# A change to a kernel

A Trainium2 kernel in raw Bass. Each change is traced through the code before it is run; then its result is given, and at the end why.

## The inputs

From the reference program:

~~~python
kernel_name = 'mk_gnn_preln_d1_gnn_r8_10062d'
_drawn_inputs = setup_inputs
def setup_inputs(seed: int=0):
    np.random.seed(seed)
    _w = jnp.asarray
    def _rec_inputs():
        import jax
        import jax.numpy as jnp
        _gk = jax.random.key(seed)
        x = -0.0003713 + 1 * jax.random.normal(jax.random.fold_in(_gk, 1), (6250, 256), jnp.float32)
        _s = jax.random.randint(jax.random.fold_in(_gk, 2), (50000,), 0, 6250, jnp.int32)
        _d = jax.random.randint(jax.random.fold_in(_gk, 3), (50000,), 0, 6250, jnp.int32)
        _loop = jnp.arange(6250, dtype=jnp.int32)
        src = jnp.concatenate([_s, _d, _loop])
        dst = jnp.concatenate([_d, _s, _loop])
        _o = jnp.argsort(dst, stable=True)
        src = src[_o]
        dst = dst[_o]
        edge_attr_96 = -4.21973e-05 + 0.999841 * jax.random.normal(jax.random.fold_in(_gk, 12), (106250, 96), jnp.float32)
        return (x, src, dst, edge_attr_96)
    x, src, dst, edge_attr_96 = _rec_inputs()
    def _L0_gnn_setup():
        import jax, jax.numpy as jnp
        import numpy as np
        N_NODES = 6250
        N_EDGES = 100000
        EDGE_F = 96
        NODE_F = 256
        GLOB_F = 64
        HIDDEN = 1024
        N_GRAPHS = 8
        MLP_IN = NODE_F + 3 * EDGE_F + GLOB_F
        key = jax.random.key(seed)
        ks = jax.random.split(key, 9)
        x = jax.random.normal(ks[0], (N_NODES, NODE_F), dtype=jnp.float32)
        edge_attr = jax.random.normal(ks[1], (N_EDGES, EDGE_F), dtype=jnp.float32)
        u = jax.random.normal(ks[2], (N_GRAPHS, GLOB_F), dtype=jnp.float32)
        W1 = jax.random.normal(ks[3], (MLP_IN, HIDDEN), dtype=jnp.float32) * (1.0 / np.sqrt(MLP_IN))
        b1 = jax.random.normal(ks[4], (HIDDEN,), dtype=jnp.float32) * 0.01
        W2 = jax.random.normal(ks[5], (HIDDEN, NODE_F), dtype=jnp.float32) * (1.0 / np.sqrt(HIDDEN))
        b2 = jax.random.normal(ks[6], (NODE_F,), dtype=jnp.float32) * 0.01
        edge_index = jax.random.randint(ks[7], (2, N_EDGES), 0, N_NODES, dtype=jnp.int64 if jax.config.jax_enable_x64 else jnp.int32)
        batch = jnp.sort(jax.random.randint(ks[8], (N_NODES,), 0, N_GRAPHS, dtype=jnp.int32))
        return {'x': x, 'edge_attr': edge_attr, 'u': u, 'W1': W1, 'b1': b1, 'W2': W2, 'b2': b2, 'edge_index': edge_index, 'batch': batch}
    _L0_gnn_all = _L0_gnn_setup()
    _L0_gnn_in = {k: v for k, v in _L0_gnn_all.items() if k in ('u', 'W1', 'b1', 'W2', 'b2')}
    del _L0_gnn_all
    return {'x': x, 'src': src, 'dst': dst, 'edge_attr_96': edge_attr_96, 'L0_gnn_u': _L0_gnn_in['u'], 'L0_gnn_W1': _L0_gnn_in['W1'], 'L0_gnn_b1': _L0_gnn_in['b1'], 'L0_gnn_W2': _L0_gnn_in['W2'], 'L0_gnn_b2': _L0_gnn_in['b2']}
def setup_inputs(seed=0):
    import zlib
    import numpy as np
    out = dict(_drawn_inputs(seed))
    spreads = {}
    factors = {'L0_gnn_b1': 8.0, 'L0_gnn_b2': 8.0}
    for name, (base, spread) in spreads.items():
        noise = np.random.default_rng([zlib.crc32(name.encode()), seed]).standard_normal(out[name].shape)
        drawn = base * np.exp(spread * noise) if base else spread * noise
        out[name] = jnp.asarray(drawn.astype(out[name].dtype))
    for name, factor in factors.items():
        out[name] = (out[name] * factor).astype(out[name].dtype)
    return out
~~~

## The kernel

This version passes the check below. Parts that the changes do not touch are left out, as marked.

~~~python
import itertools
import concourse.bass as bass
from concourse import mybir
P = 128
class Step:
    def __init__(self, const, coef=0, reg=None):
        self.const, self.coef, self.reg = const, coef, reg
    def __add__(self, n):
        return Step(self.const + n, self.coef, self.reg)
    def __sub__(self, n):
        return self + (-n)
    def __mul__(self, n):
# ... lines 13 to 20 left out
    def value(self):
        return self.const if not self.coef else self.reg * self.coef + self.const
def nth(count):
    if isinstance(count, Step):
        if count.coef:
            assert count.const > 0
            return count.value
        count = count.const
    return max(count, 0)
def gnn_block(nc, x, dst, edge, u, W1, b1, W2, b2, out):
    f32, f32r, i32 = mybir.dt.float32, mybir.dt.float32r, mybir.dt.int32
    ALU, ACT, AX = mybir.AluOpType, mybir.ActivationFunctionType, mybir.AxisListType
    N, D = x.shape
    NE, F = edge.shape
    G = u.shape[1]
    H = W1.shape[1]
    NT = -(-N // P)
    NTP = NT + 1
    BT = 4
    NB = -(-NT // BT)
    HC = H // P
    K = D + 3 * F
    assert K + G == W1.shape[0]
    KC = K // P
    KR = K - KC * P
    CAT = KC * P + 3 * KR
    NJ = 19
    CAPE = NJ * P
    WIN = 16
    XW = 8
    XR = 8
    ROW = 425
    NROW = NE // ROW
    assert NROW * ROW == NE
    LAST = N - (NT - 1) * P
    FMAX = 3.3895e38
    EPS = 1e-5
    sb = {}
    def sbuf(name, shape, dt=f32):
        sb[name] = nc.alloc_sbuf_tensor(name, shape, dt)
        return sb[name]
    w1h, w1l = sbuf("w1h", [P, KC, H], f32r), sbuf("w1l", [P, KC, H], f32r)
    w1r = sbuf("w1r", [3 * KR, H], f32r)
    w2h, w2l = sbuf("w2h", [P, HC, D], f32r), sbuf("w2l", [P, HC, D], f32r)
# ... lines 65 to 68 left out
    hf = [sbuf(f"hf{i}", [P, BT * P]) for i in range(2)]
    hh = [sbuf(f"hh{i}", [P, BT * P], f32r) for i in range(4)]
    hl = [sbuf(f"hl{i}", [P, BT * P], f32r) for i in range(4)]
    natn, ohn, elln = NJ * F, NJ * P, 2 * WIN * F
    work = sbuf("work", [P, 2 * (natn + ohn + elln)])
    natf = [work[:, i * natn:(i + 1) * natn] for i in range(2)]
    nat = [t.rearrange("p (j f) -> p j f", f=F) for t in natf]
    ohf = [work[:, 2 * natn + i * ohn:2 * natn + (i + 1) * ohn] for i in range(2)]
    onehot = [t.rearrange("p (j n) -> p j n", n=P) for t in ohf]
    ellf = [work[:, 2 * (natn + ohn) + i * elln:2 * (natn + ohn) + (i + 1) * elln] for i in range(2)]
# ... lines 79 to 94 stand in the diff
    stgi = [sbuf(f"stgi{i}", [P, 2], i32) for i in range(4)]
    ident = sbuf("ident", [P, P])
    iota = sbuf("iota", [P, P])
    e0row = sbuf("e0row", [1, NTP], i32)
    rawf = ohf
    scratch = sbuf("scratch", [P, 20 * NTP])
    cols = [scratch[:, i * NTP:(i + 1) * NTP] for i in range(20)]
    nid, cnt1, cnt2, rowi = cols[0], cols[1], cols[2], cols[3].bitcast(i32)
    rows = [natf[1][:, i * ROW:(i + 1) * ROW].bitcast(i32) for i in range(4)]
    hfw = [yc[:, :, :], yo[:, :, :]]
    small = cols[4:13]
    Dg = small[4]
    stats = scratch[:, 13 * NTP:13 * NTP + 6 * NT].rearrange("p (t s) -> p t s", s=6)
    mv = sbuf("mv", [P, NTP, 2])
    pid = sbuf("pid", [P, 1])
    shift = sbuf("shift", [NTP, NTP])
    ones = sbuf("ones", [1, P])
# ... lines 112 to 118 stand in the diff
    dm = sbuf("dm", [NTP, 8])
    xi, xif = sbuf("xi", [P, 1], i32), sbuf("xif", [P, 2])
    xw = scratch[:, 0:XW * F]
    gst = sbuf("gst", [P, 2, F])
    sumT, maxT = work[:, 0:NT * P], work[:, NT * P:2 * NT * P]
    eT = work[:, 2 * NT * P:2 * NT * P + ROW]
# ... lines 125 to 137 stand in the diff
    yps = [psum(f"yps{i}", [P, 2 * D]) for i in range(2)]
    tps, tpr = psum("tps", [P, BT * P]), psum("tpr", [P, BT * P])
    sps = [psum(f"sps{i}", [P, 512]) for i in range(2)]
    S = nc.alloc_semaphore
# ... lines 142 to 147 stand in the diff
    xs_used, e0_ready, setup_free = S("xs_used"), S("e0_ready"), S("setup_free")
    var_ready, std_ready = S("var_ready"), S("std_ready")
    ends_ready, et_ready, st_ready, dcol_ready = S("ends_ready"), S("et_ready"), S("st_ready"), S("dcol_ready")
    nat_in = [S(f"nat_in{i}") for i in range(2)]
    ndst_in = [S(f"ndst_in{i}") for i in range(4)]
    x_in = [S(f"x_in{i}") for i in range(2)]
    ell_in = [S(f"ell_in{i}") for i in range(2)]
# ... lines 155 to 162 stand in the diff
    pool_turn, sd_in, x_idx, x_in_w, x_red, x_used = (S(n) for n in ("pool_turn", "sd_in", "x_idx", "x_in_w", "x_red", "x_used"))
    flag_ready, g_in, g_used, g_upd, g_done, g_out, gc_in, gt_in, gt_used = (S(n) for n in
        ("flag_ready", "g_in", "g_used", "g_upd", "g_done", "g_out", "gc_in", "gt_in", "gt_used"))
    stored = rowbuf_in
    gathered = [16 * len(range(r, NTP, 4)) for r in range(4)]
    edge_rows = edge
    gsum = nc.dram_tensor("gsum", [NT * P, F], f32, kind="Internal").ap()
    gmax = nc.dram_tensor("gmax", [NT * P, F], f32, kind="Internal").ap()
    gcnt = nc.dram_tensor("gcnt", [1, NT * P], f32, kind="Internal").ap()
# ... lines 172 to 177 left out
    XG = 7
    XGF = NT // XG
    assert XGF * XG == NT
    xs = [ellf[i][:, 0:XG * D].rearrange("p (t d) -> p t d", d=D) for i in range(2)]
# ... lines 182 to 196 left out
    with nc.Block() as block:
        @block.sync
        def _(sp):
# ... lines 200 to 243 left out
            def body(T):
# ... lines 245 to 249 left out
                G = T + 1
                if is_tile(G):
                    with sp.If(general > 0):
                        sp.wait_ge(gt_used, nth(G))
                        n = P if (G.coef or G.const < NT - 1) else LAST
                        at = bass.ds(G.value * P, P) if G.coef else slice(G.const * P, G.const * P + n)
# ... lines 256 to 269 left out
        def _(pool):
            kw = dict(allow_small_or_imprecise_dtypes=True)
            pool.sem_inc(add_done, 1)
            pool.iota(iota[:, :], pattern=[[1, P]], base=0, channel_multiplier=0, **kw).then_inc(consts, 1)
            pool.iota(pid[:, :], pattern=[[1, 1]], base=0, channel_multiplier=1, **kw).then_inc(consts, 1)
            pool.iota(nid[:, :], pattern=[[P, NTP]], base=0, channel_multiplier=1, **kw).then_inc(consts, 1)
            pool.iota(iota16[:, :], pattern=[[1, WIN]], base=0, channel_multiplier=0, **kw).then_inc(consts, 1)
            pool.iota(tab[:, :, M_BASE], pattern=[[P, NTP]], base=0, channel_multiplier=0, **kw).then_inc(consts, 1)
            pool.memset(ones[:, :], 1.0).then_inc(consts, 1)
            pool.memset(sd[:, SC:SC + 1], N).then_inc(consts, 1)
            pool.memset(onesc[:, :], 1.0).then_inc(consts, 1)
# ... lines 281 to 296 stand in the diff
                    pool.tensor_copy(stgi[A % 4][:, :], tabi[:, bass.ds(at, 1), :]).then_inc(stg_done, 1)
                    pool.wait_ge(stg_done, nth(A * 2 + 2))
                    pool.sem_inc(pool_turn, 1)
                    for w in range(2):
# ... lines 301 to 308 stand in the diff
                            pool.wait_ge(x_used, before + q + 1)
                            pool.sem_inc(pool_turn, 1)
                            pool.drain()
                            pool.tensor_scalar(out=xif[:, 0:1], in0=xif[:, 0:1], scalar1=float(XW), scalar2=None, op0=ALU.add).then_inc(x_idx, 1)
                            pool.wait_ge(x_idx, (before + q) * 3 + 1)
                            pool.sem_inc(pool_turn, 1)
                            pool.tensor_scalar(out=xif[:, 1:2], in0=xif[:, 0:1], scalar1=g[:, M_E8:M_E8 + 1], scalar2=g[:, M_S:M_S + 1], op0=ALU.min, op1=ALU.max).then_inc(x_idx, 1)
                            pool.wait_ge(x_idx, (before + q) * 3 + 2)
                            pool.sem_inc(pool_turn, 1)
# ... lines 318 to 332 left out
                if is_tile(T):
# ... lines 334 to 336 left out
                    pool.tensor_tensor(out=xb[T % 8][:, :], in0=xin[T % 2][:, :], in1=cat[T % 2][:, 0:D], op=ALU.add).then_inc(xb_part, 1)
                    pool.wait_ge(xb_part, nth(T + 1))
                    pool.tensor_tensor(out=xb[T % 8][:, :], in0=xb[T % 8][:, :], in1=b2b[:, :], op=ALU.add).then_inc(xb_done, 1)
            pool.wait_ge(c_in, 64)
            steps(pool, body)
            for r in range(4):
                pool.wait_ge(stored[r], nth(16 * len(range(r, NT, 4)) + gathered[r]))
            for r in range(2):
# ... lines 345 to 351 stand in the diff
            act.wait_ge(r_in, 48)
            act.activation(w1r[:, :], natf[0][0:3 * KR, 0:H], ACT.Copy).then_inc(act_set, 1)
# ... lines 354 to 359 stand in the diff
            def relu(C):
                cols = columns(C)
# ... lines 362 to 364 left out
                act.activation(hf[C % 2][:, 0:cols], l1ps[C % 2][:, 0:cols], ACT.Relu, bias=b1e[:, m:m + 1]).then_inc(hi_done, 1)
                act.wait_ge(l2_done, nth(C - 3))
                act.activation(hh[C % 4][:, 0:cols], l1ps[C % 2][:, 0:cols], ACT.Relu, bias=b1e[:, m:m + 1]).then_inc(hi_done, 1)
            def body(T):
                C = (T - 4) * 2
# ... lines 370 to 376 left out
                A = T + 1
                if is_tile(A):
# ... lines 379 to 382 left out
                    act.activation(cat[A % 2][:, 0:D], xin[A % 2][:, :], ACT.Relu, bias=stg[A % 4][:, M_OFF:M_OFF + 1],
                                   scale=stg[A % 4][:, M_RSTD:M_RSTD + 1]).then_inc(h_done, 1)
# ... lines 385 to 402 left out
        def _(pe):
            pe.wait_ge(f_row, 1)
            pe.wait_ge(consts, 9)
            pe.matmul(tps[:, 0:NROW], ones[0:1, :], ff, start=True, stop=True).then_inc(f_ps, 1)
            pe.wait_ge(ends_ready, 1)
            pe.transpose(sps[0][0:NTP, 0:P], small[0][:, 0:NTP], ident[:, :]).then_inc(pe_set, 1)
            pe.wait_ge(et_ready, 1)
            pe.matmul(sps[1][0:NTP, 0:1], shift[:, :], et[:, P - 1:P], start=True, stop=True).then_inc(pe_set, 1)
            pe.matmul(l1ps[0][0:1, 0:NTP], et[:, P - 1:P], shift[:, :], start=True, stop=True).then_inc(pe_set, 1)
            pe.wait_ge(st_ready, 1)
            pe.transpose(l1ps[1][:, 0:NTP], st[:, :], ident[0:NTP, 0:NTP]).then_inc(pe_set, 1)
            pe.wait_ge(dcol_ready, 1)
# ... lines 415 to 420 stand in the diff
            for m in range(HC):
                last = pe.matmul(tpr[:, m:m + 1], w1u[:, m * P:(m + 1) * P], u0[:, :], start=True, stop=True)
            last.then_inc(pe_set, 1)
            pe.wait_ge(setup_free, 2)
# ... lines 425 to 434 left out
            def layer2(C):
# ... lines 436 to 439 left out
                for j in range(cols // P):
                    for ht, wt in ((hh, w2h), (hh, w2l), (hl, w2h)):
                        last = pe.matmul(yps[j // 2][:, (j % 2) * D:(j % 2 + 1) * D], ht[C % 4][:, j * P:(j + 1) * P], wt[:, m, :],
# ... lines 443 to 445 left out
            def body(T):
                C = (T - 4) * 2
# ... lines 448 to 465 left out
                A = T + 1
                if is_tile(A):
# ... lines 468 to 470 left out
                    for j in range(NJ):
                        last = pe.matmul(sps[A % 2][:, 0:F], onehot[A % 2][:, j, :], nat[A % 2][:, j, :], start=(j == 0), stop=(j == NJ - 1))
# ... lines 473 to 475 left out
        def _(dve):
# ... lines 477 to 483 left out
            V.tensor_scalar(out=small[1][:, 0:1], in0=pid[:, :], scalar1=1.0, scalar2=None, op0=ALU.add).then_inc(dve_set, 1)
            dve.wait_ge(dve_set, next(set_step))
            V.tensor_scalar(out=trisb[:, :], in0=iota[0:NTP, 0:NTP], scalar1=pid[0:NTP, 0:1], scalar2=None, op0=ALU.is_gt).then_inc(dve_set, 1)
            dve.wait_ge(dve_set, next(set_step))
            V.tensor_scalar(out=shift[:, :], in0=iota[0:NTP, 0:NTP], scalar1=small[1][0:NTP, 0:1], scalar2=None, op0=ALU.is_equal).then_inc(dve_set, 1)
            dve.wait_ge(dve_set, next(set_step))
            dve.wait_ge(f_in, 16)
            V.tensor_copy(ff, fi).then_inc(f_row, 1)
# ... lines 492 to 523 stand in the diff
            dve.wait_ge(et_ready, 1)
            V.tensor_copy(st[:, 1:P], et[:, 0:P - 1]).then_inc(dve_set, 1)
            dve.wait_ge(dve_set, next(set_step))
            dve.wait_ge(pe_set, 3)
            V.tensor_copy(st[:, 0:1], sps[1][0:NTP, 0:1]).then_inc(st_ready, 1)
            V.tensor_scalar(out=small[1][0:1, :], in0=l1ps[0][0:1, 0:NTP], scalar1=float(NE - CAPE), scalar2=None, op0=ALU.min).then_inc(dve_set, 1)
            dve.wait_ge(dve_set, next(set_step))
            V.tensor_copy(e0row[:, :], small[1][0:1, :]).then_inc(e0_ready, 1)
            dve.wait_ge(pe_set, 4)
            E, B = small[0], small[3]
            V.tensor_copy(B[:, :], l1ps[1][:, 0:NTP]).then_inc(dve_set, 1)
            dve.wait_ge(dve_set, next(set_step))
            V.tensor_tensor(out=Dg[:, :], in0=E[:, :], in1=B[:, :], op=ALU.subtract).then_inc(dcol_ready, 1)
            dve.wait_ge(dcol_ready, 1)
            dve.wait_ge(pe_set, 5)
            V.tensor_reduce(out=dm[:, 0:1], in_=sps[0][0:NTP, 0:P], axis=AX.X, op=ALU.max).then_inc(dve_set, 1)
            dve.wait_ge(dve_set, next(set_step))
            V.memset(dm[:, 1:2], 0.0).then_inc(dve_set, 1)
            dve.wait_ge(dve_set, next(set_step))
# ... lines 543 to 548 stand in the diff
            dve.wait_ge(dve_set, next(set_step))
            V.scalar_tensor_tensor(out=bad[0:NTP, 0:1], in0=dm[:, 0:1], scalar=float(2 * WIN + XR * XW), in1=dm[:, 3:4], op0=ALU.is_gt, op1=ALU.add).then_inc(dve_set, 1)
            dve.wait_ge(dve_set, next(set_step))
            dve.wait_ge(sd_in, 32)
            V.tensor_tensor(out=sbad[0:SR, :], in0=sd[0:SR, 0:SC], in1=sd[0:SR, 1:SC + 1], op=ALU.is_gt).then_inc(dve_set, 1)
            dve.wait_ge(dve_set, next(set_step))
            V.tensor_reduce(out=bad[0:SR, 1:2], in_=sbad[0:SR, :], axis=AX.X, op=ALU.max).then_inc(dcol_ready, 1)
# ... lines 556 to 561 stand in the diff
            dve.wait_ge(dve_set, next(set_step))
            V.tensor_tensor(out=bad[0:1, 0:1], in0=bad[0:1, 0:1], in1=bad[0:1, 1:2], op=ALU.add).then_inc(dve_set, 1)
            dve.wait_ge(dve_set, next(set_step))
            V.tensor_scalar(out=flag[:, :], in0=bad[0:1, 0:1], scalar1=0.5, scalar2=None, op0=ALU.is_gt).then_inc(flag_ready, 1)
            V.tensor_copy(tab[:, :, M_S], B[:, :]).then_inc(dve_set, 1)
            dve.wait_ge(dve_set, next(set_step))
            V.tensor_scalar(out=tab[:, :, M_E8], in0=E[:, :], scalar1=float(-XW), scalar2=None, op0=ALU.add).then_inc(dve_set, 1)
            dve.wait_ge(dve_set, next(set_step))
            V.tensor_scalar(out=tab[:, :, M_ANY], in0=Dg[:, :], scalar1=1.0, scalar2=None, op0=ALU.min).then_inc(dve_set, 1)
            dve.wait_ge(dve_set, next(set_step))
            V.tensor_scalar(out=small[5][:, :], in0=Dg[:, :], scalar1=1.0, scalar2=None, op0=ALU.max).then_inc(dve_set, 1)
# ... lines 573 to 608 stand in the diff
            dve.wait_ge(dve_set, next(set_step))
            V.tensor_tensor(out=a, in0=a, in1=v, op=ALU.mult).then_inc(dve_set, 1)
            dve.wait_ge(dve_set, next(set_step))
            V.tensor_scalar(out=a, in0=a, scalar1=-0.5, scalar2=1.5, op0=ALU.mult, op1=ALU.add).then_inc(dve_set, 1)
            dve.wait_ge(dve_set, next(set_step))
            V.memset(tab[:, NT:NTP, M_RSTD:M_OFF + 1], 0.0).then_inc(dve_set, 1)
            dve.wait_ge(dve_set, next(set_step))
            V.tensor_tensor(out=tab[:, 0:NT, M_RSTD], in0=r0, in1=a, op=ALU.mult).then_inc(dve_set, 1)
            dve.wait_ge(dve_set, next(set_step))
            V.scalar_tensor_tensor(out=tab[:, 0:NT, M_OFF], in0=mv[:, 0:NT, 0], scalar=-1.0, in1=tab[:, 0:NT, M_RSTD], op0=ALU.mult, op1=ALU.mult).then_inc(dve_set, 1)
            dve.wait_ge(dve_set, next(set_step))
# ... lines 620 to 632 stand in the diff
            with dve.If(general > 0):
                V.memset(sumT[0:F + 1, :], 0.0).then_inc(g_upd, 1)
                V.memset(maxT[0:F, :], -FMAX).then_inc(g_upd, 1)
                V.memset(eT[F:F + 1, :], 1.0).then_inc(g_upd, 1)
                with dve.Fori(0, NROW) as r:
                    dve.wait_ge(g_in, r * 32 + 32)
                    V.sem_inc(dve_turn, 1)
                    with dve.Fori(0, ROW) as j:
# ... lines 641 to 643 left out
                        V.tensor_tensor(out=maxT[0:F, bass.ds(n, 1)], in0=maxT[0:F, bass.ds(n, 1)], in1=eT[0:F, bass.ds(j, 1)], op=ALU.max)
                    V.drain()
                    V.sem_inc(g_used, 1)
                V.sem_inc(g_done, 1)
                dve.wait_ge(gc_in, 32)
                V.tensor_scalar(out=small[5][:, :], in0=tab[:, :, M_ANY], scalar1=1.0, scalar2=None, op0=ALU.max).then_inc(g_upd, 1)
                dve.wait_ge(g_upd, 4)
                V.reciprocal(tab[:, :, M_RCNT], small[5][:, :]).then_inc(g_upd, 1)
# ... lines 652 to 657 stand in the diff
                dve.wait_ge(l2_done, nth(C - 3))
                V.tensor_tensor(out=hl[C % 4][:, 0:cols], in0=hf[C % 2][:, 0:cols], in1=hh[C % 4][:, 0:cols], op=ALU.subtract).then_inc(lo_done, 1)
            def body(T):
                A = T + 2
                if is_tile(A):
                    dve.wait_ge(ndst_in[A % 4], nth((A // 4) * 16 + 16))
                    dve.wait_ge(stg_done, nth(A * 2 + 2))
                    dve.wait_ge(oh_done, nth(A))
                    V.tensor_scalar(out=dloc[:, :], in0=ndst[A % 4][:, :], scalar1=stg[A % 4][:, M_BASE:M_BASE + 1], scalar2=None, op0=ALU.subtract).then_inc(dloc_done, 1)
                    dve.wait_ge(dloc_done, nth(A + 1))
                    dve.wait_ge(sums_done, nth(A - 1))
                    V.tensor_tensor(out=onehot[A % 2][:, :, :], in0=iota[:, None, :].broadcast_to([P, NJ, P]),
                                    in1=dloc[:, :, None].broadcast_to([P, NJ, P]), op=ALU.is_equal).then_inc(oh_done, 1)
                M = T + 1
                e = ell[M % 2]
                s = stg[M % 4]
# ... lines 674 to 680 stand in the diff
                if is_tile(T):
                    b, k = (T // 4) % 2, T % 4
                    ks = slice(k * P, (k + 1) * P)
                    dve.wait_ge(hiT_done, nth(T * 2 + 2))
# ... lines 685 to 711 stand in the diff
                        dve.wait_ge(outs_done, nth(M + 1))
                        dve.wait_ge(gt_in, nth(M * 32 + 32))
                        c = cat[M % 2]
                        rc = s[:, M_RCNT:M_RCNT + 1]
                        V.tensor_copy(c[:, D:D + F], gst[:, 0, :])
                        V.tensor_scalar(out=c[:, D + F:D + 2 * F], in0=gst[:, 1, :], scalar1=s[:, M_ANY:M_ANY + 1], scalar2=None, op0=ALU.mult)
                        V.tensor_scalar(out=c[:, D + 2 * F:KC * P], in0=gst[:, 0, 0:F - KR], scalar1=rc, scalar2=None, op0=ALU.mult)
                        V.tensor_scalar(out=c[:, KC * P:CAT].rearrange("p (r k) -> p r k", k=KR), in0=gst[:, 0, None, F - KR:F].broadcast_to([P, 3, KR]),
# ... lines 720 to 743 left out
~~~

## The check

Each version is built for the chip and then run in the instruction-level simulator with its race detector on. The run must end, and the outputs must be finite and agree with the reference within bounds. A version can fail by a data race, a semaphore race, a deadlock, NaN or inf, wrong values, a read of memory that it has not written, or a refusal by the build. The simulator fills memory that was never written with NaN and refuses most reads of bytes that still belong to an earlier tile.

## Change 1, to the kernel above

~~~diff
--- before.py
+++ after.py
@@ -79,16 +79,15 @@
     ell = [t.rearrange("p (j f) -> p j f", f=F) for t in ellf]
     ndst = [sbuf(f"ndst{i}", [P, NJ], i32) for i in range(4)]
     dloc = sbuf("dloc", [P, NJ])
-    mx = sbuf("mx", [P, 2, F])
-    mx2 = sbuf("mx2", [P, F])
     mxx = sbuf("mxx", [P, F])
+    wmask = sbuf("wmask", [P, 2, WIN])
     cat = [sbuf(f"cat{i}", [P, CAT]) for i in range(2)]
     xin = [sbuf(f"xin{i}", [P, D]) for i in range(2)]
     xball = sbuf("xb", [P, 8 * D])
     xb = [xball[:, i * D:(i + 1) * D] for i in range(8)]
     yc = sbuf("yc", [P, 4, D])
     yo = sbuf("yo", [P, 4, D])
-    M_MASK, M_BOUND, M_ANY, M_RCNT, M_BASE, M_RSTD, M_OFF, M_S, M_E8, NM = 0, 16, 17, 18, 19, 20, 21, 22, 23, 24
+    M_B, M_XB, M_ANY, M_RCNT, M_BASE, M_RSTD, M_OFF, M_S, M_E8, M_LO, M_HI, NM = 0, 4, 5, 6, 7, 8, 9, 10, 11, 12, 14, 16
     tab = sbuf("tab", [P, NTP, NM])
     tabi = sbuf("tabi", [P, NTP, 2], i32)
     stg = [sbuf(f"stg{i}", [P, NM]) for i in range(4)]
@@ -112,7 +111,7 @@
     fi = yo[0:1, 0, 0:NROW].bitcast(i32)
     ff = yo[0:1, 1, 0:NROW]
     trisb = sbuf("tri", [NTP, NTP])
-    rcum = sbuf("rcum", [1, 2, NTP], i32)
+    rcum = sbuf("rcum", [1, 4, NTP], i32)
     flag = sbuf("flag", [1, 1], i32)
     onesc = sbuf("onesc", [P, 1])
     bad = sbuf("bad", [P, 2])
@@ -125,13 +124,13 @@
     gdst = work[0:1, 2 * NT * P + ROW:2 * NT * P + 2 * ROW].bitcast(i32)
     fb = hf[1][:, 0:NROW]
     et, st = sbuf("et", [NTP, P]), sbuf("st", [NTP, P])
-    m16 = [t.rearrange("p (t w) -> p t w", w=WIN) for t in
-           (natf[0][:, H:H + NTP * WIN], ellf[1][:, 7 * D:7 * D + NTP * WIN])]
     iota16 = sbuf("iota16", [P, WIN])
     u0 = sbuf("u0", [G, 1])
     w1u = ellf[0][0:G, 7 * D:7 * D + H]
     b1c = sbuf("b1c", [P, HC])
-    junk = [ellf[1][:, 7 * D + NTP * WIN:7 * D + NTP * WIN + ROW], hf[0][:, 0:ROW]]
+    junka = [sbuf(f"junka{i}", [P, ROW]) for i in range(2)]
+    nidh = sbuf("nidh", [P, NTP])
+    junk = [ellf[1][:, 7 * D:7 * D + ROW], hf[0][:, 0:ROW]]
     def psum(name, shape):
         return nc.alloc_psum_tensor(name, shape, f32)
     l1ps = [psum(f"l1ps{i}", [P, BT * P]) for i in range(2)]
@@ -142,6 +141,8 @@
     w_in, r_in, w2_in, c_in = S("w_in"), S("r_in"), S("w2_in"), S("c_in")
     consts, f_in, f_row, f_ps, f_sb = S("consts"), S("f_in"), S("f_row"), S("f_ps"), S("f_sb")
     cnt1_done, row_done, rowbuf_used = S("cnt1_done"), S("row_done"), S("rowbuf_used")
+    cnt1_act, rowbuf_act, nid_half = S("cnt1_act"), S("rowbuf_act"), S("nid_half")
+    rnd_in = S("rnd_in")
     rowbuf_in = [S(f"rows_or_stores{i}") for i in range(4)]
     dve_set, pe_set, act_set, pool_set = S("dve_set"), S("pe_set"), S("act_set"), S("pool_set")
     xs_in = [S(f"xs_in{i}") for i in range(2)]
@@ -155,8 +156,8 @@
     dloc_done, oh_done, sums_done, trans_done = S("dloc_done"), S("oh_done"), S("sums_done"), S("trans_done")
     l1_done, l2_done = S("l1_done"), S("l2_done")
     hi_done, lo_done, hiT_done, loT_done = S("hi_done"), S("lo_done"), S("hiT_done"), S("loT_done")
-    h_done, outs_done, masked, maxes, max2, out2_done = (S(n) for n in
-        ("h_done", "outs_done", "masked", "maxes", "max2", "out2_done"))
+    h_done, outs_done, masked, levels, max2, out2_done = (S(n) for n in
+        ("h_done", "outs_done", "masked", "levels", "max2", "out2_done"))
     stg_done, xb_part, xb_done, add_done, evac_done = (S(n) for n in
         ("stg_done", "xb_part", "xb_done", "add_done", "evac_done"))
     gmix, dve_turn = S("gmix"), S("dve_turn")
@@ -281,16 +282,26 @@
             pool.memset(bad[:, :], 0.0).then_inc(consts, 1)
             for t in range(NTP):
                 pool.wait_ge(row_done, nth(t // 10 + 1 if t % 10 == 0 else 0))
-                pool.wait_ge(rowbuf_used, nth(t - 3))
+                pool.wait_ge(rowbuf_act if t % 2 else rowbuf_used, nth((t - 4) // 2 + 1))
                 pool.indirect_dma_start(out=rows[t % 4], out_offset=None, in_=dst_row,
                                         in_offset=bass.IndirectOffsetOnAxis(ap=rowi[:, t:t + 1], axis=0)).then_inc(rowbuf_in[t % 4], 16)
+            for r in range(4):
+                pool.wait_ge(rowbuf_in[r], gathered[r])
+            pool.wait_ge(act_set, KC // 2 + 3)
+            for c in range(0, KC, 2):
+                pool.tensor_tensor(out=w1l[:, c:c + 2, :], in0=rawf[c // 2][:, 0:2 * H].rearrange("p (c h) -> p c h", h=H), in1=w1h[:, c:c + 2, :], op=ALU.subtract).then_inc(pool_set, 1)
+            pool.wait_ge(pool_set, KC // 2)
+            pool.tensor_tensor(out=w1r[KR:2 * KR, :], in0=natf[0][KR:2 * KR, 0:H], in1=w1r[KR:2 * KR, :], op=ALU.subtract).then_inc(pool_set, 1)
+            pool.wait_ge(pool_set, KC // 2 + 1)
+            for c in range(2):
+                pool.tensor_tensor(out=w2l[:, c * 4:(c + 1) * 4, :], in0=hfw[c], in1=w2h[:, c * 4:(c + 1) * 4, :], op=ALU.subtract).then_inc(pool_set, 1)
             pool.wait_ge(setup_free, 2)
             def body(T):
                 A = T + 2
                 if is_tile(A, NTP):
                     pool.wait_ge(outs_done, nth(A - 3))
                     pool.wait_ge(out2_done, nth(A - 3))
-                    pool.wait_ge(maxes, nth((A - 1) * 2))
+                    pool.wait_ge(gmix, nth(A - 1))
                     pool.sem_inc(pool_turn, 1)
                     at = A.value
                     pool.tensor_copy(stg[A % 4][:, :], tab[:, bass.ds(at, 1), :]).then_inc(stg_done, 1)
@@ -301,8 +312,8 @@
                         pool.indirect_dma_start(out=ellf[A % 2][:, w * WIN * F:(w + 1) * WIN * F], out_offset=None, in_=edge,
                                                 in_offset=bass.IndirectOffsetOnAxis(ap=stgi[A % 4][:, w:w + 1], axis=0)).then_inc(ell_in[A % 2], 16)
                     rounds = pool.value_load(rcum[0:1, 0, bass.ds(at, 1)], min_val=0, max_val=XR)
-                    before = pool.value_load(rcum[0:1, 1, bass.ds(at, 1)], min_val=0, max_val=XR * NTP)
                     with pool.If(rounds > 0):
+                        before = pool.value_load(rcum[0:1, 1, bass.ds(at, 1)], min_val=0, max_val=XR * NTP)
                         g = stg[A % 4]
                         pool.tensor_scalar(out=xif[:, 0:1], in0=g[:, M_S:M_S + 1], scalar1=float(WIN - XW), scalar2=None, op0=ALU.add).then_inc(pool_turn, 1)
                         with pool.Fori(0, rounds) as q:
@@ -345,7 +356,12 @@
                 pool.wait_ge(ell_in[r], nth(32 * len(range(r, NTP, 2))))
         @block.scalar
         def _(act):
-            n = 0
+            act.wait_ge(nid_half, 1)
+            act.wait_ge(f_ps, 1)
+            for t in range(1, NTP, 2):
+                act.wait_ge(cnt1_act, nth(t // 2 - 1))
+                act.activation(junka[t // 2 % 2][:, 0:NROW], tps[:, 0:NROW], ACT.Sign, bias=nidh[:, t:t + 1], scale=-1.0,
+                               accum_out=cnt1[:, t:t + 1]).then_inc(cnt1_act, 1)
             for c in range(0, KC, 2):
                 act.wait_ge(w_in, 8 * KC)
                 act.activation(w1h[:, c:c + 2, :], rawf[c // 2][:, 0:2 * H].rearrange("p (c h) -> p c h", h=H), ACT.Copy).then_inc(act_set, 1)
@@ -354,6 +370,13 @@
             act.wait_ge(w2_in, 32)
             for c in range(2):
                 act.activation(w2h[:, c * 4:(c + 1) * 4, :], hfw[c], ACT.Copy).then_inc(act_set, 1)
+            for t in range(1, NTP, 2):
+                act.wait_ge(rowbuf_in[t % 4], 16 * (t // 4 + 1))
+                act.wait_ge(rowbuf_act, nth(t // 2 - 1))
+                if t == 1:
+                    act.wait_ge(cnt1_act, NTP // 2)
+                act.activation(junka[t // 2 % 2][:, :], rows[t % 4], ACT.Sign, bias=nidh[:, t:t + 1], scale=-1.0,
+                               accum_out=cnt2[:, t:t + 1]).then_inc(rowbuf_act, 1)
             act.wait_ge(var_ready, 1)
             act.activation(small[7][:, 0:NT], small[8][:, 0:NT], ACT.Sqrt).then_inc(std_ready, 1)
             act.wait_ge(setup_free, 2)
@@ -415,6 +438,8 @@
             pe.transpose(sps[0][0:NTP, 0:P], Dg[:, :], ident[:, :]).then_inc(pe_set, 1)
             pe.wait_ge(dcol_ready, 2)
             pe.matmul(l1ps[0][0:1, 0:NTP], dm[:, 1:2], ident[0:NTP, 0:NTP], start=True, stop=True)
+            pe.matmul(l1ps[0][0:1, 64:64 + NTP], dm[:, 4:5], ident[0:NTP, 0:NTP], start=True, stop=True)
+            pe.matmul(l1ps[0][0:1, 128:128 + NTP], dm[:, 5:6], ident[0:NTP, 0:NTP], start=True, stop=True)
             pe.matmul(sps[1][0:1, 0:NTP], dm[:, 1:2], trisb[:, :], start=True, stop=True)
             pe.matmul(sps[0][0:1, 0:2], onesc[:, :], bad[:, :], start=True, stop=True).then_inc(pe_set, 1)
             pe.wait_ge(c_in, 64)
@@ -492,32 +517,49 @@
             dve.wait_ge(f_ps, 1)
             V.tensor_copy(fb, tps[:, 0:NROW]).then_inc(dve_set, 1)
             dve.wait_ge(dve_set, next(set_step))
+            V.tensor_scalar(out=nidh[:, :], in0=nid, scalar1=0.5, scalar2=None, op0=ALU.add).then_inc(nid_half, 1)
             for t in range(NTP):
-                dve.wait_ge(cnt1_done, nth(t - 1))
-                V.tensor_scalar(out=junk[t % 2][:, 0:NROW], in0=fb, scalar1=nid[:, t:t + 1], scalar2=0.0, op0=ALU.is_le, op1=ALU.add,
-                                accum_out=cnt1[:, t:t + 1]).then_inc(cnt1_done, 1)
+                if t % 2 == 0:
+                    dve.wait_ge(cnt1_done, nth(t // 2 - 1))
+                    V.tensor_scalar(out=junk[t // 2 % 2][:, 0:NROW], in0=fb, scalar1=nid[:, t:t + 1], scalar2=0.0, op0=ALU.is_le, op1=ALU.add,
+                                    accum_out=cnt1[:, t:t + 1]).then_inc(cnt1_done, 1)
                 if t % 10 == 9 or t == NTP - 1:
                     g = slice(t - t % 10, t + 1)
-                    dve.wait_ge(cnt1_done, nth(t + 1))
+                    odd = slice(t - t % 10 + 1, t + 1, 2)
+                    dve.wait_ge(cnt1_done, t // 2 + 1)
+                    dve.wait_ge(cnt1_act, (t + 1) // 2)
+                    V.tensor_scalar(out=cnt1[:, odd], in0=cnt1[:, odd], scalar1=0.5, scalar2=NROW / 2, op0=ALU.mult, op1=ALU.add).then_inc(dve_set, 1)
+                    dve.wait_ge(dve_set, next(set_step))
                     V.tensor_scalar(out=small[2][:, g], in0=cnt1[:, g], scalar1=1.0, scalar2=-1.0, op0=ALU.max, op1=ALU.add).then_inc(dve_set, 1)
                     dve.wait_ge(dve_set, next(set_step))
                     V.tensor_copy(rowi[:, g], small[2][:, g]).then_inc(row_done, 1)
-            def stats_of(t):
-                g = t // XG
-                if t % XG == 0:
-                    dve.wait_ge(xs_in[g % 2], nth(16 * (g // 2 + 1) + (16 if g == XGF - 1 else 0)))
-                V.bn_stats(out=stats[:, t, :], in_=xs[g % 2][:, t % XG, :]).then_inc(xs_used, 1)
-                dve.wait_ge(xs_used, nth(t + 1))
-                V.bn_aggr(out=mv[:, t, :], in_=stats[:, t, :]).then_inc(dve_set, 1)
-                dve.wait_ge(dve_set, next(set_step))
+            done = 0
+            steps_before = next(set_step)
+            V.sem_inc(dve_set, 1)
             for t in range(NTP):
-                dve.wait_ge(rowbuf_in[t % 4], nth(16 * (t // 4 + 1)))
-                dve.wait_ge(rowbuf_used, nth(t - 1))
-                V.tensor_scalar(out=junk[t % 2], in0=rows[t % 4], scalar1=nid[:, t:t + 1], scalar2=0.0, op0=ALU.is_le, op1=ALU.add,
-                                accum_out=cnt2[:, t:t + 1]).then_inc(rowbuf_used, 1)
-                if t < NT:
-                    stats_of(t)
-            dve.wait_ge(rowbuf_used, NTP)
+                if t % 2 == 0:
+                    dve.wait_ge(rowbuf_in[t % 4], 16 * (t // 4 + 1))
+                    dve.wait_ge(rowbuf_used, nth(t // 2 - 1))
+                    V.tensor_scalar(out=junk[t // 2 % 2], in0=rows[t % 4], scalar1=nid[:, t:t + 1], scalar2=0.0, op0=ALU.is_le, op1=ALU.add,
+                                    accum_out=cnt2[:, t:t + 1]).then_inc(rowbuf_used, 1)
+                while done < min(NT, (t + 1) * NT // (NTP - 8)):
+                    g = done // XG
+                    if done % XG == 0:
+                        dve.wait_ge(xs_in[g % 2], 16 * (g // 2 + 1) + (16 if g == XGF - 1 else 0))
+                    V.bn_stats(out=stats[:, done, :], in_=xs[g % 2][:, done % XG, :]).then_inc(xs_used, 1)
+                    done += 1
+                    if done % XG == 0:
+                        dve.wait_ge(xs_used, done)
+                        for q in range(done - XG, done):
+                            V.bn_aggr(out=mv[:, q, :], in_=stats[:, q, :]).then_inc(dve_set, 1)
+                            next(set_step)
+                if t == NTP - 7:
+                    dve.wait_ge(dve_set, XG * XGF + steps_before)
+                    V.tensor_scalar(out=small[8][:, 0:NT], in0=mv[:, 0:NT, 1], scalar1=EPS, scalar2=None, op0=ALU.add).then_inc(var_ready, 1)
+            dve.wait_ge(rowbuf_used, (NTP + 1) // 2)
+            dve.wait_ge(rowbuf_act, NTP // 2)
+            V.tensor_scalar(out=cnt2[:, 1::2], in0=cnt2[:, 1::2], scalar1=0.5, scalar2=ROW / 2, op0=ALU.mult, op1=ALU.add).then_inc(dve_set, 1)
+            dve.wait_ge(dve_set, next(set_step))
             V.scalar_tensor_tensor(out=small[0][:, :], in0=small[2][:, :], scalar=float(ROW), in1=cnt2[:, :], op0=ALU.mult, op1=ALU.add).then_inc(ends_ready, 1)
             dve.wait_ge(pe_set, 1)
             V.tensor_copy(et[:, :], sps[0][0:NTP, 0:P]).then_inc(et_ready, 1)
@@ -543,6 +585,10 @@
             for q in range(XR):
                 V.scalar_tensor_tensor(out=dm[:, 1:2], in0=dm[:, 0:1], scalar=float(2 * WIN + q * XW), in1=dm[:, 1:2], op0=ALU.is_gt, op1=ALU.add).then_inc(dve_set, 1)
                 dve.wait_ge(dve_set, next(set_step))
+            V.tensor_scalar(out=dm[:, 4:5], in0=et[:, P - 1:P], scalar1=float(NE - WIN), scalar2=None, op0=ALU.is_gt).then_inc(dve_set, 1)
+            dve.wait_ge(dve_set, next(set_step))
+            V.tensor_tensor(out=dm[:, 5:6], in0=dm[:, 1:2], in1=dm[:, 4:5], op=ALU.add).then_inc(dve_set, 1)
+            dve.wait_ge(dve_set, next(set_step))
             V.tensor_scalar(out=dm[:, 2:3], in0=st[:, 0:1], scalar1=float(NE - CAPE), scalar2=float(CAPE), op0=ALU.min, op1=ALU.add).then_inc(dve_set, 1)
             dve.wait_ge(dve_set, next(set_step))
             V.tensor_tensor(out=dm[:, 3:4], in0=et[:, P - 1:P], in1=dm[:, 2:3], op=ALU.is_gt).then_inc(dve_set, 1)
@@ -556,6 +602,10 @@
             dve.wait_ge(pe_set, 6)
             V.tensor_copy(rcum[:, 0, :], l1ps[0][0:1, 0:NTP]).then_inc(dve_set, 1)
             dve.wait_ge(dve_set, next(set_step))
+            V.tensor_copy(rcum[:, 2, :], l1ps[0][0:1, 64:64 + NTP]).then_inc(dve_set, 1)
+            dve.wait_ge(dve_set, next(set_step))
+            V.tensor_copy(rcum[:, 3, :], l1ps[0][0:1, 128:128 + NTP]).then_inc(dve_set, 1)
+            dve.wait_ge(dve_set, next(set_step))
             V.tensor_copy(rcum[:, 1, :], sps[1][0:1, 0:NTP]).then_inc(dve_set, 1)
             dve.wait_ge(dve_set, next(set_step))
             V.tensor_copy(bad[0:1, :], sps[0][0:1, 0:2]).then_inc(dve_set, 1)
@@ -573,36 +623,50 @@
             dve.wait_ge(dve_set, next(set_step))
             V.reciprocal(tab[:, :, M_RCNT], small[5][:, :]).then_inc(dve_set, 1)
             dve.wait_ge(dve_set, next(set_step))
-            V.tensor_scalar(out=small[5][:, :], in0=Dg[:, :], scalar1=float(WIN), scalar2=2.0, op0=ALU.is_ge, op1=ALU.mult).then_inc(dve_set, 1)
-            dve.wait_ge(dve_set, next(set_step))
-            V.tensor_scalar(out=tab[:, :, M_BOUND], in0=small[5][:, :], scalar1=-1.0, scalar2=FMAX, op0=ALU.add, op1=ALU.mult).then_inc(dve_set, 1)
-            dve.wait_ge(dve_set, next(set_step))
-            V.tensor_scalar(out=small[5][:, :], in0=B[:, :], scalar1=float(NE - WIN), scalar2=None, op0=ALU.min).then_inc(dve_set, 1)
-            dve.wait_ge(dve_set, next(set_step))
-            V.scalar_tensor_tensor(out=small[6][:, :], in0=E[:, :], scalar=float(-WIN), in1=B[:, :], op0=ALU.add, op1=ALU.max).then_inc(dve_set, 1)
-            dve.wait_ge(dve_set, next(set_step))
-            V.tensor_copy(tabi[:, :, 0], small[5][:, :]).then_inc(dve_set, 1)
-            dve.wait_ge(dve_set, next(set_step))
-            V.tensor_scalar(out=tabi[:, :, 1], in0=small[6][:, :], scalar1=float(NE - WIN), scalar2=None, op0=ALU.min).then_inc(dve_set, 1)
-            dve.wait_ge(dve_set, next(set_step))
-            V.tensor_tensor(out=small[6][:, :], in0=E[:, :], in1=small[5][:, :], op=ALU.subtract).then_inc(dve_set, 1)
-            dve.wait_ge(dve_set, next(set_step))
-            V.tensor_tensor(out=small[5][:, :], in0=B[:, :], in1=small[5][:, :], op=ALU.subtract).then_inc(dve_set, 1)
-            dve.wait_ge(dve_set, next(set_step))
-            sl = iota16[:, None, :].broadcast_to([P, NTP, WIN])
-            V.tensor_tensor(out=m16[0], in0=sl, in1=small[6][:, :, None].broadcast_to([P, NTP, WIN]), op=ALU.is_ge).then_inc(dve_set, 1)
-            dve.wait_ge(dve_set, next(set_step))
-            V.tensor_tensor(out=m16[1], in0=sl, in1=small[5][:, :, None].broadcast_to([P, NTP, WIN]), op=ALU.is_lt).then_inc(dve_set, 1)
-            dve.wait_ge(dve_set, next(set_step))
-            V.tensor_tensor(out=m16[0], in0=m16[0], in1=m16[1], op=ALU.add).then_inc(dve_set, 1)
-            dve.wait_ge(dve_set, next(set_step))
-            V.tensor_scalar(out=m16[0], in0=m16[0], scalar1=-2.0, scalar2=1.0, op0=ALU.mult, op1=ALU.add).then_inc(dve_set, 1)
-            dve.wait_ge(dve_set, next(set_step))
-            V.tensor_scalar(out=tab[:, :, M_MASK:M_MASK + WIN], in0=m16[0], scalar1=FMAX, scalar2=None, op0=ALU.mult).then_inc(dve_set, 1)
-            dve.wait_ge(dve_set, next(set_step))
-            V.tensor_scalar(out=small[8][:, 0:NT], in0=mv[:, 0:NT, 1], scalar1=EPS, scalar2=None, op0=ALU.add).then_inc(var_ready, 1)
+            lev = [tab[:, :, M_B + i] for i in range(4)]
+            for i in range(4):
+                V.tensor_scalar(out=lev[i], in0=Dg[:, :], scalar1=float(WIN >> i), scalar2=None, op0=ALU.is_ge).then_inc(dve_set, 1)
+                dve.wait_ge(dve_set, next(set_step))
+            W2nd, tr = small[6], small[5]
+            V.tensor_scalar(out=W2nd[:, :], in0=E[:, :], scalar1=-1.0, scalar2=None, op0=ALU.add).then_inc(dve_set, 1)
+            dve.wait_ge(dve_set, next(set_step))
+            for i in range(4):
+                V.scalar_tensor_tensor(out=W2nd[:, :], in0=lev[i], scalar=float(-(WIN >> (i + 1))), in1=W2nd[:, :], op0=ALU.mult, op1=ALU.add).then_inc(dve_set, 1)
+                dve.wait_ge(dve_set, next(set_step))
+            V.tensor_scalar(out=tr[:, :], in0=W2nd[:, :], scalar1=float(NE - WIN), scalar2=None, op0=ALU.is_gt).then_inc(dve_set, 1)
+            dve.wait_ge(dve_set, next(set_step))
+            for i in range(4):
+                V.tensor_tensor(out=lev[i], in0=lev[i], in1=tr[:, :], op=ALU.max).then_inc(dve_set, 1)
+                dve.wait_ge(dve_set, next(set_step))
+                V.tensor_scalar(out=lev[i], in0=lev[i], scalar1=2.0, scalar2=-1.0, op0=ALU.mult, op1=ALU.add).then_inc(dve_set, 1)
+                dve.wait_ge(dve_set, next(set_step))
+            V.tensor_scalar(out=tab[:, :, M_B:M_B + 4], in0=tab[:, :, M_B:M_B + 4], scalar1=FMAX, scalar2=None, op0=ALU.mult).then_inc(dve_set, 1)
+            dve.wait_ge(dve_set, next(set_step))
+            V.tensor_scalar(out=tab[:, :, M_XB], in0=Dg[:, :], scalar1=float(2 * WIN), scalar2=2.0, op0=ALU.is_gt, op1=ALU.mult).then_inc(dve_set, 1)
+            dve.wait_ge(dve_set, next(set_step))
+            V.tensor_scalar(out=tab[:, :, M_XB], in0=tab[:, :, M_XB], scalar1=-1.0, scalar2=FMAX, op0=ALU.add, op1=ALU.mult).then_inc(dve_set, 1)
+            dve.wait_ge(dve_set, next(set_step))
+            starts = [small[1], small[6]]
+            V.tensor_scalar(out=starts[0][:, :], in0=B[:, :], scalar1=float(NE - WIN), scalar2=None, op0=ALU.min).then_inc(dve_set, 1)
+            dve.wait_ge(dve_set, next(set_step))
+            V.tensor_scalar(out=starts[1][:, :], in0=W2nd[:, :], scalar1=float(NE - WIN), scalar2=0.0, op0=ALU.min, op1=ALU.max).then_inc(dve_set, 1)
+            dve.wait_ge(dve_set, next(set_step))
+            for w in range(2):
+                V.tensor_copy(tabi[:, :, w], starts[w][:, :]).then_inc(dve_set, 1)
+                dve.wait_ge(dve_set, next(set_step))
+                lo_, hi_ = tab[:, :, M_LO + w], tab[:, :, M_HI + w]
+                V.tensor_tensor(out=lo_, in0=B[:, :], in1=starts[w][:, :], op=ALU.subtract).then_inc(dve_set, 1)
+                dve.wait_ge(dve_set, next(set_step))
+                V.tensor_tensor(out=lo_, in0=lo_, in1=tr[:, :], op=ALU.mult).then_inc(dve_set, 1)
+                dve.wait_ge(dve_set, next(set_step))
+                V.tensor_tensor(out=starts[w][:, :], in0=E[:, :], in1=starts[w][:, :], op=ALU.subtract).then_inc(dve_set, 1)
+                dve.wait_ge(dve_set, next(set_step))
+                V.tensor_scalar(out=hi_, in0=tr[:, :], scalar1=float(-WIN), scalar2=float(WIN), op0=ALU.mult, op1=ALU.add).then_inc(dve_set, 1)
+                dve.wait_ge(dve_set, next(set_step))
+                V.tensor_tensor(out=hi_, in0=hi_, in1=starts[w][:, :], op=ALU.max).then_inc(dve_set, 1)
+                dve.wait_ge(dve_set, next(set_step))
             dve.wait_ge(std_ready, 1)
-            r0, a, v = small[6][:, 0:NT], small[5][:, 0:NT], small[8][:, 0:NT]
+            r0, a, v = small[2][:, 0:NT], small[5][:, 0:NT], small[8][:, 0:NT]
             V.reciprocal(r0, small[7][:, 0:NT]).then_inc(dve_set, 1)
             dve.wait_ge(dve_set, next(set_step))
             V.tensor_tensor(out=a, in0=r0, in1=r0, op=ALU.mult).then_inc(dve_set, 1)
@@ -620,13 +684,8 @@
             dve.wait_ge(pe_set, 7)
             V.tensor_tensor(out=b1e[:, :], in0=tpr[:, 0:HC], in1=b1c[:, :], op=ALU.add).then_inc(dve_set, 1)
             dve.wait_ge(dve_set, next(set_step))
-            dve.wait_ge(act_set, KC // 2 + 3)
-            for c in range(0, KC, 2):
-                V.tensor_tensor(out=w1l[:, c:c + 2, :], in0=rawf[c // 2][:, 0:2 * H].rearrange("p (c h) -> p c h", h=H), in1=w1h[:, c:c + 2, :], op=ALU.subtract)
-            V.tensor_tensor(out=w1r[KR:2 * KR, :], in0=natf[0][KR:2 * KR, 0:H], in1=w1r[KR:2 * KR, :], op=ALU.subtract)
-            for c in range(2):
-                last = V.tensor_tensor(out=w2l[:, c * 4:(c + 1) * 4, :], in0=hfw[c], in1=w2h[:, c * 4:(c + 1) * 4, :], op=ALU.subtract)
-            last.then_inc(setup_free, 1)
+            dve.wait_ge(pool_set, KC // 2 + 3)
+            V.sem_inc(setup_free, 1)
             dve.wait_ge(setup_free, 1)
             dve.wait_ge(flag_ready, 1)
             general = dve.value_load(flag[0:1, 0:1], min_val=0, max_val=1)
@@ -652,6 +711,11 @@
                 V.tensor_scalar(out=tab[:, :, M_ANY], in0=tab[:, :, M_ANY], scalar1=1.0, scalar2=None, op0=ALU.min).then_inc(g_upd, 1)
                 dve.wait_ge(g_upd, 6)
             V.sem_inc(setup_free, 1)
+            def level(M, e, s, i):
+                h = WIN >> (i + 1)
+                w = e.rearrange("p (w j) f -> p w (j f)", w=2)
+                V.scalar_tensor_tensor(out=w[:, :, 0:h * F], in0=w[:, :, h * F:2 * h * F], scalar=s[:, M_B + i:M_B + i + 1],
+                                       in1=w[:, :, 0:h * F], op0=ALU.min, op1=ALU.max).then_inc(levels, 1)
             def lo(C):
                 cols = columns(C)
                 dve.wait_ge(hi_done, nth((C + 1) * 2))
@@ -674,7 +738,33 @@
                 if is_tile(M):
                     dve.wait_ge(ell_in[M % 2], nth((M // 2) * 32 + 32))
                     dve.wait_ge(stg_done, nth(M * 2 + 2))
-                    V.tensor_tensor(out=e[:, 0:WIN, :], in0=e[:, 0:WIN, :], in1=s[:, M_MASK:M_MASK + WIN, None].broadcast_to([P, WIN, F]), op=ALU.min).then_inc(masked, 1)
+                    extra = dve.value_load(rcum[0:1, 3, bass.ds(M.value, 1)], min_val=0, max_val=XR + 1)
+                    with dve.If(extra > 0):
+                        past = dve.value_load(rcum[0:1, 2, bass.ds(M.value, 1)], min_val=0, max_val=1)
+                        with dve.If(past > 0):
+                            dve.wait_ge(out2_done, nth(M))
+                            V.sem_inc(masked, 1)
+                            for w in range(2):
+                                V.tensor_scalar(out=wmask[:, w, :], in0=iota16[:, :], scalar1=s[:, M_LO + w:M_LO + w + 1], scalar2=None, op0=ALU.is_ge)
+                                V.drain()
+                                V.scalar_tensor_tensor(out=wmask[:, w, :], in0=iota16[:, :], scalar=s[:, M_HI + w:M_HI + w + 1], in1=wmask[:, w, :], op0=ALU.is_lt, op1=ALU.mult)
+                                V.drain()
+                            V.tensor_scalar(out=wmask[:, :, :], in0=wmask[:, :, :], scalar1=2.0, scalar2=-1.0, op0=ALU.mult, op1=ALU.add)
+                            V.drain()
+                            V.tensor_scalar(out=wmask[:, :, :], in0=wmask[:, :, :], scalar1=FMAX, scalar2=None, op0=ALU.mult)
+                            V.drain()
+                            V.tensor_tensor(out=e[:, :, :], in0=e[:, :, :], in1=wmask[:, :, :].rearrange("p w j -> p (w j)")[:, :, None].broadcast_to([P, 2 * WIN, F]), op=ALU.min)
+                            V.drain()
+                        rounds = dve.value_load(rcum[0:1, 0, bass.ds(M.value, 1)], min_val=0, max_val=XR)
+                        before = dve.value_load(rcum[0:1, 1, bass.ds(M.value, 1)], min_val=0, max_val=XR * NTP)
+                        with dve.Fori(0, rounds) as q:
+                            dve.wait_ge(x_in_w, (before + q) * 16 + 16)
+                            V.tensor_reduce(out=mxx[:, :], in_=xw.rearrange("p (j f) -> p f j", f=F), axis=AX.X, op=ALU.max).then_inc(x_red, 1)
+                            dve.wait_ge(x_red, before + q + 1)
+                            V.scalar_tensor_tensor(out=e[:, 0, :], in0=mxx[:, :], scalar=s[:, M_XB:M_XB + 1], in1=e[:, 0, :], op0=ALU.min, op1=ALU.max).then_inc(x_used, 1)
+                            dve.wait_ge(x_used, before + q + 2)
+                            V.sem_inc(dve_turn, 1)
+                    level(M, e, s, 0)
                 C = (T - 4) * 2
                 if is_chunk(C):
                     lo(C)
@@ -685,27 +775,14 @@
                     V.tensor_tensor(out=inl[b][:, :, ks], in0=tps[:, :].rearrange("p (c n) -> p c n", n=P), in1=inh[b][:, :, ks], op=ALU.subtract)
                     V.tensor_tensor(out=inr[b][2 * KR:3 * KR, ks], in0=tpr[2 * KR:3 * KR, 0:P], in1=inr[b][2 * KR:3 * KR, ks], op=ALU.subtract).then_inc(loT_done, 1)
                 if is_tile(M):
-                    dve.wait_ge(masked, nth(M + 1))
-                    dve.wait_ge(max2, nth(M))
-                    V.tensor_reduce(out=mx[:, 0, :], in_=e[:, 0:WIN, :].rearrange("p j f -> p f j"), axis=AX.X, op=ALU.max).then_inc(maxes, 1)
-                    V.tensor_reduce(out=mx[:, 1, :], in_=e[:, WIN:2 * WIN, :].rearrange("p j f -> p f j"), axis=AX.X, op=ALU.max).then_inc(maxes, 1)
-                    dve.wait_ge(maxes, nth(M * 2 + 2))
-                    dve.wait_ge(out2_done, nth(M))
-                    rounds = dve.value_load(rcum[0:1, 0, bass.ds(M.value, 1)], min_val=0, max_val=XR)
-                    with dve.If(rounds > 0):
-                        before = dve.value_load(rcum[0:1, 1, bass.ds(M.value, 1)], min_val=0, max_val=XR * NTP)
-                        with dve.Fori(0, rounds) as q:
-                            dve.wait_ge(x_in_w, (before + q) * 16 + 16)
-                            dve.wait_ge(x_used, before + q + 1)
-                            V.tensor_reduce(out=mxx[:, :], in_=xw.rearrange("p (j f) -> p f j", f=F), axis=AX.X, op=ALU.max).then_inc(x_red, 1)
-                            dve.wait_ge(x_red, before + q + 1)
-                            V.tensor_tensor(out=mx[:, 1, :], in0=mx[:, 1, :], in1=mxx[:, :], op=ALU.max).then_inc(x_used, 1)
-                            dve.wait_ge(x_used, before + q + 2)
-                            V.sem_inc(dve_turn, 1)
-                    V.scalar_tensor_tensor(out=mx2[:, :], in0=mx[:, 1, :], scalar=s[:, M_BOUND:M_BOUND + 1], in1=mx[:, 0, :], op0=ALU.min, op1=ALU.max).then_inc(max2, 1)
+                    for i in range(1, 4):
+                        dve.wait_ge(levels, nth(M * 4 + i))
+                        level(M, e, s, i)
+                    dve.wait_ge(levels, nth(M * 4 + 4))
+                    V.tensor_tensor(out=e[:, 0, :], in0=e[:, 0, :], in1=e[:, WIN, :], op=ALU.max).then_inc(max2, 1)
                     dve.wait_ge(max2, nth(M + 1))
                     dve.wait_ge(trans_done, nth(M - 1))
-                    V.tensor_scalar(out=cat[M % 2][:, D + F:D + 2 * F], in0=mx2[:, :], scalar1=s[:, M_ANY:M_ANY + 1], scalar2=None, op0=ALU.mult).then_inc(gmix, 1)
+                    V.tensor_scalar(out=cat[M % 2][:, D + F:D + 2 * F], in0=e[:, 0, :], scalar1=s[:, M_ANY:M_ANY + 1], scalar2=None, op0=ALU.mult).then_inc(gmix, 1)
                     dve.wait_ge(gmix, nth(M + 1))
                     V.sem_inc(dve_turn, 1)
                     with dve.If(general > 0):
~~~

### Trace

1. The diff, in order:
 - Buffers: `mx`, `mx2` and `m16` go; `wmask`, `junka`, `nidh` come; the `tab` columns are renumbered with NM=16; `rcum` gets four rows.
 - Semaphores: `cnt1_act`, `rowbuf_act`, `nid_half`, `rnd_in` are new; `levels` replaces `maxes`.
 - Pool: gather waits split by parity; takes over the low-half weight subtractions; `gmix` replaces `maxes`; `before` moves inside the If.
 - ACT: counts odd columns with Sign, into `cnt1` and `cnt2`.
 - PE: two more matmuls into `l1ps[0]`.
 - DVE setup: even columns only, regrouped statistics, `dm` 4 and 5, new tables, `pool_set` wait.
 - DVE body: a max tree in place in `e`, a mask under `past`, rounds moved earlier.

2. Sizes: NT=49, NTP=50, KC=4, KR=32, H=1024, NROW=250, ROW=425. Per partition, added: `wmask` 128 B, `junka` 3400, `nidh` 200, `rcum` 400. Removed: 1152 for `mx`/`mx2`, 1600 from `tab`, 128 from `stg`. Net growth is about 1.2 KiB; the total cannot be formed from the printed lines. Columns 0-3, 4, 5, 6, 7, 8-9, 10, 11, 12-13, 14-15 fill NM=16 without overlap.

3. Can ACT read `tps` while DVE copies it to `fb`? The Trainium skill's PSUM page makes two engines on one bank and quadrant an error, reads included. ACT waits `nid_half`, which DVE raises after `dve.wait_ge(dve_set, next(set_step))` on that copy. `f_ps` covers the matmul. Printed setup matmuls after it use other banks. Ordered.

4. Sign count: `Sign(nid+0.5-value)` is +1 for value <= nid, else -1, never 0. The sum is 2c-250, and `0.5*s + NROW/2` returns c. For ROW it is 0.5*s+212.5, also exact. At t=9 the odd slice is 1,3,5,7,9 with `cnt1_act` >= 5, and `cnt1_done` >= 5 for 0,2,4,6,8. At t=49 both are 25. `junka`: t=5 reuses slot 0 and waits for 1; the cnt2 pass starts after `cnt1_act` 25. The counts hold.

5. Row buffers: at t=4 pool waits `rowbuf_used` >= 1 (t=0); at t=5 `rowbuf_act` >= 1 (t=1); at t=49 (45//2)+1=23, which covers t=45. Each wait names the engine that read that slot. ACT waits `rowbuf_in[t % 4]` for 16*(t//4+1), t=49 giving 208 = 16*13, which equals the gathers t=1..49 on slot 1. The odd `cnt2` columns are rescaled only after `rowbuf_act` 25.

6. Does the unwaited `V.sem_inc(dve_set, 1)` spoil the step count? `steps_before` is the total including it. Forty-nine `bn_aggr` increments follow, with `next(set_step)` forty-nine times. At t=43, (44*49)//42=51, so `done` is already 49; the wait is 49+steps_before, the exact total. `mv` is then complete. `xs_used` is waited before each seven `bn_aggr`. Exact.

7. Weight subtractions on pool: `act_set` reaches 2+1+2=5=KC//2+3. Pool increments 2+1+2=5 and DVE waits 5 before `setup_free`. Operands are all SBUF, legal for GpSimd. `natf[0]`, `ohf`, `yc`, `yo` are read after ACT's waits on `w_in`, `r_in`, `w2_in`. `w1r` in place touches partitions 32-63 only, each core on its own partitions. PE waits `setup_free` 2, which follows. Left-out lines could use `pool_set`; no printed line does.

8. Do the extra `start=True` matmuls damage columns 0:50 of `l1ps[0]`? The PSUM page says the flag clears bits, not data, and none of these accumulate. Columns 64:114 and 128:178 are disjoint; the earlier reader of 0:50 was waited before `dcol_ready` 2. `dm` 4 and 5 are written and waited before it too. `rcum` rows 2 and 3 are copied after `pe_set` 6.

9. Tables. Degree 12: levels are 0,1,1,1 so W2nd=E-1-4-2-1=E-8; windows are the first 8 and last 8, covering 12. Degree 16-32: E-16. Degree 3: E-2, first two and last two. Degree 1: E-1. Degree 0 is clamped to at least 0 and multiplied by `M_ANY`=0. With W2nd > NE-16, `tr` sets every level open; starts clamp to NE-16, lo=B-start, hi=E-start. A non-`tr` node gets lo=0, hi>=16, so nothing is masked. `starts[1]` is W2nd itself, rewritten only after `tr` was taken; `tr` in `small[5]` lives until hi is done, and `a` reuses it later. FMAX times ±1 is finite.

10. Tree: level 0 merges 8 rows into 8, then 4, 2, 1 in both windows; `levels` goes 4M+1..4M+4, and each next level waits for the one before. For M=0 the waits are 1,2,3,4; for M=48, 193..196. Output and in1 coincide, in0 is disjoint. Then row 16 is folded into row 0 and `gmix` reads row 0.

11. Is `ellf` reused too soon? Pool for A waits `gmix` >= A-1, which is tile A-2's last read of that half. `stg[A % 4]` was used by A-4, covered.

12. The `past` branch, tile 48: `wmask` steps are separated by `V.drain()`; the PSUM page says a drain waits for the engine to go fully idle. The masked `e` is drained before level 0. `out2_done` >= 48 needs ACT's tile 47 only under `general > 0`. The same wait stood in every body before, later in it; whether ACT's left-out lines could need this body's `lo` cannot be read. Step-47 inputs printed here (onehot, gmix) come from earlier DVE bodies.

13. Rounds: for tile 48 with `rounds`=0, `Fori(0, rounds)` runs under `extra > 0`, where previously an If on rounds guarded it. A loop testing at its end would wait for a missing `x_in_w`. The printed lines do not define the loop that way; a range of zero trips is empty. With rounds above 0, `mxx` reuse is covered by `x_used, before + q + 2`, the same wait orders row 0 before level 0, and XB admits only degree > 32. Pool has issued tile M's ell gather before its rounds and needs only `x_used`, so DVE waiting here meets it.

14. Weighing: every count and value traced closes. The riskiest new access is ACT's read of `tps`, closed by `nid_half` after the waited copy. The remaining doubts are the zero-trip loop on tile 48, and left-out lines that may count `rowbuf_used` or `cnt1_done`, both possible hangs. The forecast is a pass.

Verdict before the run: it passes the check (chance of passing: 75 in 100).

### Result

The version deadlocked.

~~~text
DeadlockException: Deadlock detected!
simulate(): machine quiescent with 30 timeline(s) still parked — deadlock:
  core 0 I-2947: parked on SemWait { wait: SyncWait { sync_type: semaphore, id: 165, ant_name: Some("evac_done"), wait_mode: sem_ge_imm, wait_value: Some(41), wait_reg: None }, receive_overhead_ns: 8 }
  core 0 I-3585: parked on SemWait { wait: SyncWait { sync_type: semaphore, id: 149, ant_name: Some("l1_done"), wait_mode: sem_ge_imm, wait_value: Some(89), wait_reg: None }, receive_overhead_ns: 4 }
  core 0 I-4954: parked on SemWait { wait: SyncWait { sync_type: semaphore, id: 152, ant_name: Some("lo_done"), wait_mode: sem_ge_imm, wait_value: Some(87), wait_reg: None }, receive_overhead_ns: 29 }
  core 0 I-8370: parked on SemWait { wait: SyncWait { sync_type: semaphore, id: 171, ant_name: Some("x_in_w"), wait_mode: sem_ge_reg, wait_value: None, wait_reg: Some("DVE_tmp_8367") }, receive_overhead_ns: 7 }
~~~

## Trying a fix

Step 13 names this fault but then dismissed it. `lo_done` 87 is `lo(86)`: T=47, M=48. DVE is parked on `x_in_w` because `Fori(0, rounds)` likely enters with `rounds`=0 when `past`=1. The moved DVE block lost `If(rounds > 0)`; a repair can restore it, as Pool has around its own gather loop.

~~~diff
--- before.py
+++ after.py
@@ -757,12 +757,13 @@
                             V.drain()
                         rounds = dve.value_load(rcum[0:1, 0, bass.ds(M.value, 1)], min_val=0, max_val=XR)
-                        before = dve.value_load(rcum[0:1, 1, bass.ds(M.value, 1)], min_val=0, max_val=XR * NTP)
-                        with dve.Fori(0, rounds) as q:
-                            dve.wait_ge(x_in_w, (before + q) * 16 + 16)
-                            V.tensor_reduce(out=mxx[:, :], in_=xw.rearrange("p (j f) -> p f j", f=F), axis=AX.X, op=ALU.max).then_inc(x_red, 1)
-                            dve.wait_ge(x_red, before + q + 1)
-                            V.scalar_tensor_tensor(out=e[:, 0, :], in0=mxx[:, :], scalar=s[:, M_XB:M_XB + 1], in1=e[:, 0, :], op0=ALU.min, op1=ALU.max).then_inc(x_used, 1)
-                            dve.wait_ge(x_used, before + q + 2)
-                            V.sem_inc(dve_turn, 1)
+                        with dve.If(rounds > 0):
+                            before = dve.value_load(rcum[0:1, 1, bass.ds(M.value, 1)], min_val=0, max_val=XR * NTP)
+                            with dve.Fori(0, rounds) as q:
+                                dve.wait_ge(x_in_w, (before + q) * 16 + 16)
+                                V.tensor_reduce(out=mxx[:, :], in_=xw.rearrange("p (j f) -> p f j", f=F), axis=AX.X, op=ALU.max).then_inc(x_red, 1)
+                                dve.wait_ge(x_red, before + q + 1)
+                                V.scalar_tensor_tensor(out=e[:, 0, :], in0=mxx[:, :], scalar=s[:, M_XB:M_XB + 1], in1=e[:, 0, :], op0=ALU.min, op1=ALU.max).then_inc(x_used, 1)
+                                dve.wait_ge(x_used, before + q + 2)
+                                V.sem_inc(dve_turn, 1)
                     level(M, e, s, 0)
                 C = (T - 4) * 2
~~~

With `rounds`=0 the guarded block issues no wait on `x_in_w`, so DVE goes from the drained mask to level 0 and then to `lo(86)`. With `rounds` above 0 nothing changes. No count or buffer size moves. The remaining risk is a second fault behind the stall, in tile 48's masked values or in the final waits of left-out lines; the earlier tiles ran through, which outweighs it. Chance of passing: 87 in 100.

The patched version passed the check.

The run confirms that the restored guard clears the stall and that no second fault was hidden behind it (the patched version was not run on a chip). The patch cures the fault: with no rounds DVE no longer asks for a gather that Pool does not issue. It gives up nothing of the change beyond one nested branch. An `If` on `rounds` beside the `extra` block, before `level(M, e, s, 0)`, would also serve.

## Why change 1 failed

A `Fori` whose runtime count is 0 still enters its body here; the two runs show it, since the guard alters the path only for a count of 0. Before the change `with dve.If(rounds > 0):` kept that count out. `extra` also counts `past`. The line that raises `x_in_w` is among the left-out Pool lines; that it stands in Pool's guarded loop is inferred from the waits, and the stall and the cure agree with it. On a chip (not run) the wait would be for an increment that nothing issues; the Trainium skill's page on debugging hangs lists unsatisfiable semaphore waits as a cause.

The trace in hindsight. Step 13 went wrong. It reached the right tile and the missing increment, then closed with "The printed lines do not define the loop that way; a range of zero trips is empty." That carried Python's meaning of a range over to a loop with a register count, without support.

The printed code pointed the other way. The removed DVE lines and Pool both wrap `Fori(0, rounds)` in an `If` on `rounds > 0`. If zero trips were empty, neither loop would need it. The patched version gives DVE the wrapper back; Pool never lost its own.

Step 14 listed the loop as only a doubt, although the last tile always passes the new condition: it ends at edge 106250, above `NE - WIN`, which is 106234. Its "every count and value traced closes" was false as well, because the `x_in_w` count for that tile does not close without rounds. The counts in steps 6 and 10 hold on recount.

To carry over. When a change replaces or widens the `If` around a `Fori` with a runtime count, check whether the count can be 0 inside the new condition; here a zero count still entered the body and waited for an increment that the other engine's guard withheld.
